# A change to a kernel

A Trainium2 kernel in raw Bass. Each change is traced through the code before it is run; then its result is given, and at the end why.

## The inputs

From the reference program:

~~~python
kernel_name = 'mk_flamingo_gated_d4_seqx_r8_5355d6'
~~~

The reference program's inputs, by name, type and shape:

~~~text
x: float32 [2, 256, 512]
ctx_4096: float32 [2, 512, 512]
g_xattn: float32 [4]
g_ffn: float32 [4]
L0_xattn_Wq: float32 [512, 4096]
L0_xattn_Wk: float32 [512, 512]
L0_xattn_Wv: float32 [512, 512]
L0_xattn_Wo: float32 [4096, 512]
L0_ffn_W_org: float32 [512, 512]
L0_ffn_lora_down: float32 [8, 512, 64]
L0_ffn_lora_up: float32 [8, 64, 512]
L0_ffn_lora_keys: float32 [8, 128]
L0_ffn_Wq: float32 [128, 512]
L1_xattn_Wq: float32 [1536, 512]
L1_xattn_Wk: float32 [384, 512]
L1_xattn_Wv: float32 [384, 512]
L1_xattn_Wo: float32 [512, 1536]
L1_ffn_route_w: float32 [8, 512]
L1_ffn_A: float32 [8, 16, 512]
L1_ffn_Bw: float32 [8, 512, 16]
L2_xattn_Wq: float32 [512, 512]
L2_xattn_Wk: float32 [512, 128]
L2_xattn_Wv: float32 [512, 128]
L2_xattn_Wo: float32 [512, 512]
L2_ffn_gate_w: float32 [1376, 512]
L2_ffn_up_w: float32 [1376, 512]
L2_ffn_down_w: float32 [512, 1376]
L2_ffn_gate_a: float32 [16, 512]
L2_ffn_gate_b: float32 [1376, 16]
L2_ffn_up_a: float32 [16, 512]
L2_ffn_up_b: float32 [1376, 16]
L2_ffn_down_a: float32 [16, 1376]
L2_ffn_down_b: float32 [512, 16]
L3_xattn_x1_scale: float32 [1]
L3_xattn_x1_zp: float32 [1]
L3_xattn_x2_scale: float32 [1]
L3_xattn_x2_zp: float32 [1]
L3_ffn_w_gate: float32 [1376, 512]
L3_ffn_w_up: float32 [1376, 512]
L3_ffn_w_down: float32 [512, 1376]
~~~

## The kernel

This version passes the check below. Parts that the changes do not touch are left out, as marked.

~~~python
from contextlib import ExitStack
import concourse.bass as bass
from concourse import mybir
ALU = mybir.AluOpType
ACT = mybir.ActivationFunctionType
AX = mybir.AxisListType
F32 = mybir.dt.float32
F32R = mybir.dt.float32r
BF16 = mybir.dt.bfloat16
U32 = mybir.dt.uint32
U16 = mybir.dt.uint16
F8 = mybir.dt.float8e4
P = 128
D = 512
KT = D // P
B = 2
ROWS = 512
RT = ROWS // P
CTX = 512
S = CTX + ROWS // B
VT = S // P
HI, LO = 0, 1
PAIRS = ((HI, HI), (HI, LO), (LO, HI))
FH = 1376
FT = -(-FH // P)
FPAD = FT * P
QCH = 3 * FT
MXB = 32
NQ = D // MXB
# ... lines 30 to 33 left out
class Count:
    def __init__(self, sem):
        self.sem, self.n, self.it, self.per = sem, 0, None, 0
    def enter(self, it, per):
        self.it, self.per, self.base, self.n = it, per, self.n, 0
    def leave(self, trips):
        assert self.n == self.per, (self.sem, self.n, self.per)
        self.n, self.it = self.base + trips * self.per, None
    def at(self, n):
        return n if self.it is None else self.it * self.per + (self.base + n)
    def inc(self, instruction):
        instruction.then_inc(self.sem, 1)
        self.n += 1
        return self.n
    def wait(self, engine, n=None):
        engine.wait_ge(self.sem, self.at(self.n if n is None else n))
class Attention:
    def __init__(self, tag, heads, kv, hd, tiles, first_tile, before):
# ... lines 52 to 54 left out
        self.pairs = self.items // 2
        self.scale = float(hd) ** -0.5
# ... lines 57 to 110 left out
        count.update({n: self.items for n in ("scores", "nmax", "exps", "turned", "pT_hi", "pT")})
        count.update({n: self.pairs for n in ("pv", "oT_hi", "oT")})
        self.before = before.after if before else dict.fromkeys(count, 0)
        self.after = {n: self.before[n] + count[n] for n in count}
A0 = Attention("l0", 32, 4, 128, (2, 5, 8, 11, 18, 21, 24, 27), 0, None)
A1 = Attention("l1", 16, 4, 96, (2, 5, 10), 8, A0)
def build(nc, t, out):
    with ExitStack() as ctx:
        sems = {}
        def sem(name):
            if name not in sems:
                sems[name] = ctx.enter_context(nc.semaphore(name))
            return sems[name]
        def sb(name, shape, dt=F32, scope=ctx):
            return scope.enter_context(nc.sbuf_tensor(name, shape, dt))
        ps = ctx.enter_context(nc.psum_tensor("ps", [P, 8, 512], F32))
        w3gu = nc.dram_tensor("w3gu", (2, FPAD, D), BF16, kind="Internal").ap()
        w3d = nc.dram_tensor("w3d", (D, FPAD), BF16, kind="Internal").ap()
# ... lines 129 to 141 left out
        dve_seq = Count(sem("dve_seq"))
# ... lines 143 to 197 left out
        with ExitStack() as grp:
# ... lines 199 to 201 left out
            top = sb("top", [P, RT, 1], F32, grp)
# ... lines 203 to 227 left out
        wguT = sb("wguT", [P, 2, KT, FPAD], BF16)
        wdT = sb("wdT", [P, FT, D], BF16)
        identb = sb("identb", [P, P], BF16)
        amax = sb("amax", [P, 3, 64])
        minv = sb("minv", [P, 64])
# ... lines 233 to 242 left out
        peak2 = sb("peak2", [P, 3, 64, 2], BF16)
# ... lines 244 to 254 left out
        with ExitStack() as grp:
# ... lines 256 to 258 left out
            me = sb("me", [P, FPAD], F32, grp)
            mh = sb("mh", [P, FPAD], F32, grp)
            h8 = sb("h8", [P, FPAD], F8, grp)
            x8 = sb("x8", [P, D], F8, grp)
            hq = sb("hq", [P, 2, FPAD], BF16, grp)
# ... lines 264 to 270 left out
        def add_to_x(r, b, gate, counter):
            nc.vector.scalar_tensor_tensor(x[:, r, :], bank(b), tg[:, gate:gate + 1], x[:, r, :],
                                           ALU.mult, ALU.add).then_inc(counter, 1)
        def ln_first_dve(v):
            v.wait_ge(sem("x_loaded"), 16)
            for r in range(RT):
                dve_seq.inc(nc.vector.bn_stats(stat[:, r, :], x[:, r, :]))
            dve_seq.wait(v)
            for r in range(RT):
                dve_seq.inc(nc.vector.bn_aggr(mv[:, r, :], stat[:, r, :]))
# ... lines 281 to 283 left out
            for r in range(RT):
                nc.vector.tensor_scalar(xn[:, r, :], x[:, r, :], mv[:, r, 0:1], rstd[:, r:r + 1],
                                        ALU.subtract, ALU.mult).then_inc(sem("rows_ready"), 1)
        def ln_row(s, r):
            return 1 + RT * (s - 1) + r + 1
        def ln_row_variance(v, s, r, counter, value):
# ... lines 290 to 292 left out
            dve_seq.inc(nc.vector.bn_stats(stat[:, r, :], x[:, r, :]))
            dve_seq.wait(v)
            dve_seq.inc(nc.vector.bn_aggr(mv[:, r, :], stat[:, r, :]))
            dve_seq.wait(v)
            nc.vector.tensor_scalar(vare[:, r:r + 1], mv[:, r, 1:2], 1e-5, None, ALU.add).then_inc(sem("ln_var"), 1)
        def ln_row_out(v, s, r):
            v.wait_ge(sem("ln_rstd"), ln_row(s, r))
            nc.vector.tensor_scalar(xn[:, r, :], x[:, r, :], mv[:, r, 0:1], rstd[:, r:r + 1],
                                    ALU.subtract, ALU.mult).then_inc(sem("rows_ready"), 1)
# ... lines 302 to 317 left out
        def turn_row(pe, u, r):
# ... lines 319 to 324 left out
            last.then_inc(sem("turned"), 1)
# ... lines 326 to 335 left out
        def turn_act(a, u, plain=False, which=range(RT)):
            for r in which:
                a.wait_ge(sem("turned"), RT * u + r + 1)
# ... lines 339 to 341 left out
        def turn_dve(v, u, which=range(RT)):
# ... lines 343 to 348 left out
        EXP = 0x7F800000
        def blocks(ap):
            return ap.rearrange("p (b c) -> p b c", c=MXB)
        def per_block(ap):
            return ap.unsqueeze(2).to_broadcast([ap.shape[0], ap.shape[1], MXB])
# ... lines 354 to 356 left out
        def att_sp(sp, A, u, between=None):
# ... lines 358 to 363 left out
            def store_weights(n):
                sp.wait_ge(sem("w3_done"), n * 4 + 4)
                gate_up = w3gu.rearrange("w (f p) n -> p f w n", p=P)
                down = w3d.rearrange("(k p) (f c) -> p f k c", p=P, c=P)
                sp.dma_start(gate_up[:, n],
# ... lines 369 to 402 left out
        def att_pool(g, A, layer_norm):
            def round_weights(n):
                g.wait_ge(sem("w3_step"), n * 3 + 3)
                nc.gpsimd.tensor_tensor(w3turn[:], one[:], one[:], ALU.mult)
# ... lines 407 to 414 left out
                nc.gpsimd.tensor_tensor(blocks(w3o[:]), blocks(w3o[:]), per_block(w3scale[:]),
                                        ALU.mult).then_inc(sem("w3_done"), 1)
            for j, entry in enumerate(A.stream):
                w, h, part = entry
                n = KT * A.hd
                if w == "k":
                    dst, src = wk[:, :, 0:n], raw[:, j % 2, 0:n]
                    att_wait(g, A, "w_full", A.place["K", h - 1, 1] if h else 0)
                elif w == "v":
                    dst, src = wv[:, :, part * n:(part + 1) * n], raw[:, j % 2, 0:n]
                    att_wait(g, A, "w_full", A.place["V", h - 2, 5] if h else 0)
                elif w == "q":
                    dst, src = wq[:, h % 2, :, 0:n], raw[:, j % 2, 0:n]
                    att_wait(g, A, "w_full", A.place["Q", h - 2, 0] if h >= 2 else 0)
                else:
                    dst, src = wo[0:A.hd, h % 2], raw[0:A.hd, j % 2, :]
                    att_wait(g, A, "w_full", A.place["O", h - 2, RT - 1] if h >= 2 else 0)
                att_wait(g, A, f"raw{j % 2}", 16 * (j // 2 + 1))
                nc.gpsimd.tensor_tensor(dst[:, HI], src, one[0:src.shape[0], :].to_broadcast(src.shape),
                                        ALU.mult).then_inc(sem("att_split_hi"), 1)
                att_wait(g, A, "split_hi", j + 1)
                nc.gpsimd.tensor_tensor(dst[:, LO], src, dst[:, HI].bitcast(F32),
# ... lines 437 to 448 left out
        def att_pe(pe, A, u):
            hd = A.hd
            vv = values_of[A]
            def wait(name, n):
                att_wait(pe, A, name, n)
            def job(what):
# ... lines 455 to 464 left out
                elif kind == "V":
                    wait("split", A.split["v", h, 1])
                    batch, j = divmod(c, 3)
                    for i in range(2):
                        for k in range(KT):
                            for xp, wp in PAIRS:
                                if j < 2:
                                    lo = batch * CTX + (2 * j + i) * P
                                    keys = ctxT[:, xp, k, lo:lo + P]
                                else:
                                    lo = batch * (ROWS // B) + i * P
                                    keys = xT[:, xp, k, lo:lo + P]
# ... lines 477 to 498 left out
            def scores(n):
# ... lines 500 to 507 left out
                if n >= 2:
                    wait("exps", n - 1)
                sc = ps[:, 2 * (n % 2):2 * (n % 2) + 2, :].rearrange("p a c -> p (a c)")
                for lo, hi in ((0, 512), (512, S)):
                    for qp, kp in PAIRS:
                        last = nc.tensor.matmul(sc[:, lo:hi], qT[0:hd, h % 2, qp, r * P:(r + 1) * P],
                                                kT[0:hd, kp, b, lo:hi], start=(qp, kp) == PAIRS[0],
                                                stop=(qp, kp) == PAIRS[-1])
                last.then_inc(sem("att_scores"), 1)
            def turn(m):
                wait("exps", m + 1)
                wait("pT", m)
                for j in range(VT):
                    last = nc.tensor.transpose(ps[:, 4 + j // 3, (j % 3) * P:(j % 3 + 1) * P],
                                               prob[:, m % 3, j * P:(j + 1) * P], ident[:])
                last.then_inc(sem("att_turned"), 1)
# ... lines 524 to 555 left out
            for n, inner, end in A.steps:
# ... lines 557 to 560 left out
                if 2 <= n < A.items + 2:
                    turn(n - 2)
# ... lines 563 to 580 left out
        def att_act(a, A, gate):
            hd = A.hd
            def wait(name, n):
                att_wait(a, A, name, n)
            def job(what):
# ... lines 586 to 588 left out
                to, src = projected(A, what, HI)
                scale = {"K": 1.0, "Q": A.scale, "V": tg[:, gate:gate + 1]}[what[0]]
                nc.scalar.activation(to, src, ACT.Copy, scale=scale).then_inc(sem("att_w_hi"), 1)
            def turned(m):
                wait("turned", m + 1)
                if m >= 4:
                    wait("pv", m // 2 - 1)
                nc.scalar.activation(turned_p(m, HI), ps[:, 4:6, 0:S // 2].rearrange(
                    "p a (j c) -> p a j c", j=3), ACT.Copy).then_inc(sem("att_pT_hi"), 1)
            def exponentials(n):
                wait("nmax", n + 1)
                if n >= 3:
                    wait("turned", n - 2)
# ... lines 602 to 606 left out
            for n, inner, end in A.steps:
# ... lines 608 to 612 left out
                if 2 <= n < A.items + 2:
                    turned(n - 2)
# ... lines 615 to 624 left out
        def att_dve(v, A, gate):
            hd = A.hd
            def wait(name, n):
                att_wait(v, A, name, n)
            def job(what):
                kind, h, c = what
                if kind == "O":
# ... lines 632 to 635 left out
                    nc.vector.scalar_tensor_tensor(x[:, c, :], bank(A.bank[what]), rden[:, n:n + 1], x[:, c, :],
                                                   ALU.mult, ALU.add).then_inc(sem("att_w"), 1)
                    return
                wait("w_hi", A.hi_place[what])
                to, src = projected(A, what, LO)
                hi, _ = projected(A, what, HI)
                if kind == "K":
                    nc.vector.tensor_tensor(to, src, hi.bitcast(F32), ALU.subtract).then_inc(sem("att_w"), 1)
                else:
                    scale = A.scale if kind == "Q" else tg[:, gate:gate + 1]
                    nc.vector.scalar_tensor_tensor(to, src, scale, hi.bitcast(F32), ALU.mult,
                                                   ALU.subtract).then_inc(sem("att_w"), 1)
            def block_maxima(n):
                v.wait_ge(sem("w3_raw"), n * 16 + 16)
                nc.vector.tensor_reduce(w3amax[:], blocks(w3in[:]), AX.X, ALU.max,
                                        apply_absolute_value=True).then_inc(sem("w3_small"), 1)
# ... lines 652 to 654 left out
                nc.vector.tensor_scalar(w3inv[:].bitcast(U32), w3amax[:].bitcast(U32), EXP, EXP,
                                        ALU.bitwise_and, ALU.bitwise_xor).then_inc(sem("w3_small"), 1)
                nc.vector.tensor_scalar(w3amax[:].bitcast(U32), w3amax[:].bitcast(U32), EXP, None,
                                        ALU.bitwise_and).then_inc(sem("w3_small"), 1)
            def scale_weights(n):
# ... lines 660 to 662 left out
                nc.vector.scalar_tensor_tensor(blocks(w3y[:]), blocks(w3in[:]), 2.0, per_block(w3inv[:]), ALU.mult,
                                               ALU.mult).then_inc(sem("w3_scaled"), 1)
            def step_of_weights(n):
                v.wait_ge(sem("w3_scaled"), n + 1)
                nc.vector.tensor_scalar(w3a[:].bitcast(U32), w3y[:].bitcast(U32), EXP, None,
                                        ALU.bitwise_and).then_inc(sem("w3_step"), 1)
                nc.vector.tensor_scalar(w3scale[:], w3amax[:], 0.25, None, ALU.mult).then_inc(sem("w3_step"), 1)
                v.wait_ge(sem("w3_step"), n * 3 + 2)
                nc.vector.tensor_scalar(w3a[:], w3a[:], 1.0, RNE * 0.5, ALU.max, ALU.mult).then_inc(sem("w3_step"), 1)
            for what in A.first:
                job(what)
            for n, inner, end in A.steps:
                if n < A.items:
                    wait("scores", n + 1)
                    sc = ps[:, 2 * (n % 2):2 * (n % 2) + 2, :].rearrange("p a c -> p (a c)")
                    nc.vector.tensor_reduce(nmax[:, n % 32:n % 32 + 1], sc[:, 0:S], AX.X, ALU.max,
# ... lines 679 to 681 left out
                if n % RT == 0 and RT <= n <= A.items:
                    wait("exps", n)
# ... lines 684 to 777 left out
        def mlp0_act(a):
            a.wait_ge(sem("f0_small"), 1)
            nc.scalar.activation(qc[:], bank(0, B), ACT.Copy,
                                 scale=1.0 / (ROWS // B) * float(P) ** -0.5).then_inc(sem("f0_qc"), 1)
# ... lines 782 to 784 left out
        def mlp0_dve(v):
            v.wait_ge(sem("xT_hi"), RT * 2)
            nc.vector.tensor_reduce(msum[:], xTf[:].rearrange("p k (b n) -> p k b n", b=B), AX.X,
                                    ALU.add).then_inc(sem("f0_msum"), 1)
            v.wait_ge(sem("f0_small"), 2)
            nc.vector.tensor_reduce(soft[:, 8:9], bank(1, 8, B), AX.X, ALU.max,
                                    negate=True).then_inc(sem("f0_nmax"), 1)
            v.wait_ge(sem("f0_exp"), 1)
            dve_seq.inc(nc.vector.reciprocal(soft[:, 10:11], soft[:, 9:10]))
            dve_seq.wait(v)
            nc.vector.tensor_scalar(coef[:], soft[:, 0:8], soft[:, 10:11], None, ALU.mult).then_inc(sem("f0_coef"), 1)
# ... lines 796 to 801 left out
            for k in range(KT):
                v.wait_ge(sem("f0_h"), k + 1)
                for b in range(B):
                    nc.vector.tensor_scalar(hT[:, k, b * 256:(b + 1) * 256], ps[:, k, b * 256:(b + 1) * 256],
                                            spread[:, k, b:b + 1], None, ALU.mult).then_inc(sem("f0_hT"), 1)
# ... lines 807 to 838 left out
        def mlp1_dve(v):
            for e in range(8):
                last = nc.vector.memset(order8[:, e:e + 1], float(8 - e))
            dve_seq.inc(last)
            logits = ps[:, 4:8, P:P + 8]
            v.wait_ge(sem("f1_h"), 1)
            dve_seq.inc(nc.vector.tensor_reduce(top[:], logits, AX.X, ALU.max))
            dve_seq.wait(v)
            dve_seq.inc(nc.vector.tensor_tensor(hit[:], logits, top[:].to_broadcast([P, RT, 8]), ALU.is_equal))
            dve_seq.wait(v)
            dve_seq.inc(nc.vector.tensor_tensor(hit[:], hit[:], order8[:].unsqueeze(1).to_broadcast([P, RT, 8]),
                                                ALU.mult))
            dve_seq.wait(v)
            dve_seq.inc(nc.vector.tensor_reduce(best[:], hit[:], AX.X, ALU.max))
            dve_seq.wait(v)
            dve_seq.inc(nc.vector.tensor_tensor(hit[:], hit[:], best[:].to_broadcast([P, RT, 8]), ALU.is_equal))
            dve_seq.wait(v)
            dve_seq.inc(nc.vector.tensor_tensor(hit[:], hit[:], top[:].to_broadcast([P, RT, 8]), ALU.mult))
            dve_seq.wait(v)
            for r in range(RT):
                nc.vector.tensor_tensor(wh[:, r, :].rearrange("p (e n) -> p e n", e=8),
                                        ps[:, 4 + r, 0:P].rearrange("p (e n) -> p e n", e=8),
                                        hit[:, r, :].unsqueeze(2).to_broadcast([P, 8, 16]),
                                        ALU.mult).then_inc(sem("f1_wh"), 1)
# ... lines 863 to 868 left out
        def att2_split_pool(g, w, given, name, n):
            g.wait_ge(sem(name), 16)
            nc.gpsimd.tensor_tensor(w[:, HI], given[:], one[:].unsqueeze(2).to_broadcast(given.shape),
                                    ALU.mult).then_inc(sem("l2_w_hi"), 1)
# ... lines 873 to 1062 left out
        def q_slots(r, slot):
            return qrow[:, r].rearrange("p c (a n) -> p c a n", a=2)[:, :, :, slot * L2D:(slot + 1) * L2D]
        def k_slots(c, slot):
            return krow[:, 2 * c:2 * c + 2].rearrange("p t g n -> p (t g) n")[:, :, slot * L2D:(slot + 1) * L2D]
        def kv_part(c, lo):
            return bank(KV_BANK[c]).rearrange("p (t w n) -> p t w n", t=2, n=L2D)[:, :, lo * L2KV:(lo + 1) * L2KV, :]
        def att2_kv_act(a, c):
            a.wait_ge(sem("l2_kv_full"), c + 1)
            for slot in range(2):
                nc.scalar.activation(rounded(krow[:, 2 * c:2 * c + 2, :, slot * L2D:(slot + 1) * L2D]),
# ... lines 1073 to 1075 left out
        def att2_rows_act(a):
            for r in range(RT):
                a.wait_ge(sem("l2_qrow_full"), r + 1)
                for slot in (0, 2):
                    nc.scalar.activation(rounded(q_slots(r, slot)), by_head(bank(4 + r)), ACT.Copy,
                                         scale=float(L2D) ** -0.5).then_inc(sem("l2_qrow_hi"), 1)
# ... lines 1082 to 1124 left out
                    shifted(g + 1, 0)
                if i == 6 and g + 1 < G2:
                    shifted(g + 1, 1)
                if i == 7 and g + 2 < G2:
                    queries(g + 2, 1)
            outputs(G2 - 1)
        def att2_kv_dve(v, c):
            v.wait_ge(sem("l2_kv_hi"), c + 1)
            nc.vector.tensor_tensor(rounded(krow[:, 2 * c:2 * c + 2, :, 2 * L2D:3 * L2D]), kv_part(c, 0),
                                    krow[:, 2 * c:2 * c + 2, :, 0:L2D], ALU.subtract).then_inc(sem("l2_kv"), 1)
        def att2_dve(v):
            for r in range(RT):
                v.wait_ge(sem("l2_qrow_hi"), 2 * (r + 1))
                nc.vector.scalar_tensor_tensor(rounded(q_slots(r, 1).rearrange("p c a n -> p (c a) n")),
                                               bank(4 + r).rearrange("p (h n) -> p h n", h=L2H),
                                               float(L2D) ** -0.5,
                                               q_slots(r, 0).rearrange("p c a n -> p (c a) n"),
                                               ALU.mult, ALU.subtract).then_inc(sem("l2_qrow"), 1)
            def shift(n):
                g, i = divmod(n, N2)
                p, r, hh = pe_row(i)
                v.wait_ge(sem("l2_scores"), n + 1)
                at_ = 64 * hh + L2K
                nc.vector.tensor_reduce(qrow[:, r, 2 * g + p, at_:at_ + 1], bank(n % 2), AX.X, ALU.max,
                                        negate=True).then_inc(sem("l2_nmax"), 1)
            def rows(g):
                v.wait_ge(sem("l2_rows_full"), g + 1)
                out_rows = bank(6).rearrange("p (m n) -> p m n", n=32)
                nc.vector.reciprocal(rden2[:], out_rows[:, :, L2D]).then_inc(sem("l2_rden"), 1)
                v.wait_ge(sem("l2_rden"), g + 1)
                nc.vector.tensor_tensor(
                    xn[:, :, g * 64:(g + 1) * 64].rearrange("p r (c n) -> p r c n", c=4),
                    bank(6).rearrange("p (r c n) -> p r c n", r=RT, c=4)[:, :, :, 0:L2D],
                    rden2[:].rearrange("p (r c) -> p r c", r=RT).unsqueeze(3).to_broadcast([P, RT, 4, L2D]),
                    ALU.mult).then_inc(sem("l2_rows"), 1)
            v.wait_ge(sem("l2_pads"), 5)
            for n in range(AHEAD2):
                shift(n)
            for n in range(STEPS2):
                g, i = divmod(n, T2)
                for m in (AHEAD2 + 2 * n, AHEAD2 + 2 * n + 1):
                    if m < G2 * N2:
                        shift(m)
                if i == 3 and g:
                    rows(g - 1)
            rows(G2 - 1)
            v.wait_ge(sem("l2_rows"), G2)
            v.sem_inc(sem("rows_ready"), RT)
        def att2_out_dve(v):
            for r in range(RT):
                v.wait_ge(sem("l2_out"), r + 1)
# ... lines 1176 to 1204 stand in the diff
            sp.wait_ge(sem("l2_kv_full"), 4)
            for j in range(3):
                sp.dma_start(f2raw[:, j], t["f2_w"][j]).then_inc(sem(f"f2_raw{j}"), 16)
            for c in range(3):
                sp.dma_start(f2gb[32 * c:32 * c + 32], t["f2_gb"].rearrange("j r (w n) -> r j w n", w=2)).then_inc(
                    sem("f2_gb"), 16)
            sp.dma_start(f2a_raw[:], t["f2_a"].rearrange("(k p) n -> p k n", p=P)).then_inc(sem("f2_a"), 16)
        def mlp2_sp(sp):
            sp.wait_ge(sem("layer_done"), 5)
            sp.dma_start(f2db[:], t["f2_db"]).then_inc(sem("f2_db"), 16)
            sp.dma_start(sz[:], t["l3_sz"].partition_broadcast(P)).then_inc(sem("l3_sz"), 16)
            sp.dma_start(ctxn[:], t["ctx"].rearrange("(c p) n -> p c n", p=P)).then_inc(sem("l3_ctx"), 16)
            sp.wait_ge(sem("w3_stored"), 32 * FT)
            for j in range(3, FT):
                sp.wait_ge(sem("f2_wg"), j - 2)
                sp.wait_ge(sem("f2_wd"), j - 2)
                sp.dma_start(f2raw[:, j % 3], t["f2_w"][j]).then_inc(sem(f"f2_raw{j % 3}"), 16)
                if j in (4, 5):
                    sp.dma_start_transpose(wguT[:, j - 4], w3gu[j - 4]).then_inc(sem("m3_wT"), 16)
                if j == 6:
                    sp.dma_start_transpose(wdT[:], w3d).then_inc(sem("m3_wT"), 16)
        def f2_loads(j):
            return j // 3 * 16 + 16
        def f2_split_lo(g, part, n):
            lo, hi = W_COLS[part]
            g.wait_ge(sem(f"f2_{part}_hi"), n + 1)
            nc.gpsimd.tensor_tensor(f2w[:, n % 2, LO, lo:hi], f2raw[:, n % 3, lo:hi],
                                    f2w[:, n % 2, HI, lo:hi].bitcast(F32), ALU.subtract).then_inc(
                                        sem(f"f2_{part}"), 1)
        def mlp2_early_pool(g):
            flat = "p j w n -> p (j w n)"
            g.wait_ge(sem("f2_gb"), 48)
            g.wait_ge(sem("l2_k3T"), 2 * G2)
            nc.gpsimd.tensor_tensor(f2gb3[:].rearrange(flat), f2gb[:].rearrange(flat),
                                    one[0:96, :].to_broadcast([96, FT * 2 * P]), ALU.mult).then_inc(sem("f2_gb_hi"), 1)
            g.wait_ge(sem("f2_gb_hi"), 1)
            nc.gpsimd.tensor_tensor(f2gb3[64:96].rearrange(flat), f2gb[64:96].rearrange(flat),
                                    f2gb3[64:96].rearrange(flat).bitcast(F32), ALU.subtract).then_inc(sem("f2_gb_lo"), 1)
            g.wait_ge(sem("f2_gb_lo"), 1)
            for n in range(2):
                f2_split_lo(g, "wg", n)
                f2_split_lo(g, "wd", n)
        def mlp2_pool(g):
            g.wait_ge(sem("layer_done"), 5)
            nc.gpsimd.memset(identb[:], 0.0).then_inc(sem("constb"), 1)
            nc.gpsimd.memset(pick[:], 0.0).then_inc(sem("constb"), 1)
            nc.gpsimd.memset(unshift[:], -(RNE + 128.0)).then_inc(sem("constb"), 1)
            g.wait_ge(sem("constb"), 3)
            nc.gpsimd.memset(pick[:, 32:33], 1.0).then_inc(sem("constb"), 1)
            nc.gpsimd.affine_select(out=identb[:], in_=identb[:], compare_op=ALU.not_equal, fill=1.0, base=0,
# ... lines 1255 to 1266 left out
        def mlp2_pe(pe):
# ... lines 1268 to 1278 left out
            def gate_up(j):
                pe.wait_ge(sem("f2_wg"), j + 1)
                for w in range(2):
                    if j:
                        pe.wait_ge(sem(("f2_e", "f2_h")[w]), j)
                    for k in range(KT):
                        for wp, xp in PAIRS:
                            nc.tensor.matmul(bank(4 + w), f2w[:, j % 2, wp, w * D + k * P:w * D + (k + 1) * P],
                                             xT[:, xp, k, :], start=(k == 0 and (wp, xp) == PAIRS[0]), stop=False)
                    if j == 0 and w == 0:
                        pe.wait_ge(sem("f2_aT_lo"), 1)
                        pe.wait_ge(sem("f2_gb_lo"), 1)
                    nc.tensor.matmul(bank(4 + w), f2gb3[:, j, w, :], f2aT[:],
                                     start=False, stop=True).then_inc(sem(("f2_gate", "f2_up")[w]), 1)
# ... lines 1293 to 1304 left out
            gate_up(0)
            for j in range(1, FT):
                gate_up(j)
# ... lines 1308 to 1317 left out
        def f2_split_hi(a, part, n):
            lo, hi = W_COLS[part]
# ... lines 1320 to 1325 left out
            nc.scalar.activation(f2w[:, n % 2, HI, lo:hi], f2raw[:, n % 3, lo:hi],
# ... lines 1327 to 1334 left out
        def mlp2_act(a):
            a.wait_ge(sem("f2_a"), 16)
            a.wait_ge(sem("layer_done"), 5)
            nc.scalar.activation(thrice(f2a[:, HI]), f2a_raw[:].unsqueeze(2).to_broadcast([P, KT, 3, 32]),
                                 ACT.Copy).then_inc(sem("f2_a_hi"), 1)
        def mlp2_loop_act(a):
            a.wait_ge(sem("f2_aT_full"), 1)
            nc.scalar.activation(f2aT[:], bank(7, 512, 96), ACT.Copy).then_inc(sem("f2_aT"), 1)
            def exps(j):
                a.wait_ge(sem("f2_gate"), j + 1)
                nc.scalar.activation(fe[:], bank(4), ACT.Silu).then_inc(sem("f2_e"), 1)
# ... lines 1346 to 1349 left out
            exps(0)
            for j in range(FT):
# ... lines 1352 to 1357 left out
                if j + 1 < FT:
                    exps(j + 1)
# ... lines 1360 to 1366 left out
        def mlp2_split_dve(v):
            v.wait_ge(sem("f2_a_hi"), 1)
            nc.vector.memset(zeros[:].bitcast(F32), 0.0)
            nc.vector.tensor_tensor(thrice(f2a[:, LO]), f2a_raw[:].unsqueeze(2).to_broadcast([P, KT, 3, 32]),
                                    thrice(f2a[:, HI]).bitcast(F32), ALU.subtract).then_inc(sem("f2_a_split"), 1)
        def consts3_dve(v):
            v.wait_ge(sem("l3_sz"), 16)
            two = sz[:].rearrange("p (a b) -> p a b", b=2)
            dve_seq.inc(nc.vector.reciprocal(inv[:], two[:, :, 0]))
            dve_seq.inc(nc.vector.tensor_scalar(zc[:, 0:2], two[:, :, 1], -1.0, 128.0, ALU.mult, ALU.add))
            dve_seq.inc(nc.vector.tensor_tensor(zc[:, 2:3], sz[:, 0:1], sz[:, 2:3], ALU.mult))
            dve_seq.wait(v)
            dve_seq.inc(nc.vector.tensor_tensor(zc[:, 2:3], zc[:, 2:3], tg[:, 6:7], ALU.mult))
            dve_seq.inc(nc.vector.memset(zrow[:], 0.0))
            dve_seq.wait(v)
            dve_seq.inc(nc.vector.tensor_scalar(zrow[0:1, 0:1], zc[0:1, 0:1], 1.0, None, ALU.mult))
            dve_seq.inc(nc.vector.tensor_scalar(zrow[32:33, 0:1], zc[32:33, 0:1], float(D), None, ALU.mult))
            dve_seq.inc(nc.vector.tensor_scalar(zrow[32:33, 1:2], zc[32:33, 1:2], 1.0, None, ALU.mult))
            dve_seq.wait(v)
            v.sem_inc(sem("l3_consts"), 1)
        def quantise_context(v, stage):
            if stage == 0:
                v.wait_ge(sem("l3_ctx"), 16)
                dve_seq.inc(nc.vector.tensor_scalar(ctxn[:], ctxn[:], inv[:, 1:2], sz[:, 3:4], ALU.mult, ALU.add))
            if stage == 1:
                dve_seq.wait(v)
                dve_seq.inc(nc.vector.tensor_scalar(ctxn[:], ctxn[:], 0.0, 255.0, ALU.max, ALU.min))
# ... lines 1394 to 1397 left out
        def mlp2_dve(v):
# ... lines 1399 to 1401 left out
            for j in range(FT):
# ... lines 1403 to 1406 left out
                nc.vector.tensor_tensor(fh[:], bank(5), fe[:], ALU.mult).then_inc(sem("f2_h"), 1)
# ... lines 1408 to 1435 left out
        def att3_pe(pe):
            def turn(r):
                pe.wait_ge(sem("l3_q1"), r + 1)
                for k in range(KT):
                    last = nc.tensor.transpose(bank(r)[:, k * P:(k + 1) * P], xn[:, r, k * P:(k + 1) * P], ident[:])
                last.then_inc(sem("b_turned"), 1)
# ... lines 1442 to 1455 left out
            turn(0)
            for r in range(RT):
                if r + 1 < RT:
                    turn(r + 1)
                product(r)
                zero_points(r)
        def ln_small_act(a, s, r):
            at_ = (s - 6) * RT + r
            a.wait_ge(sem("ln_var"), ln_row(s, r))
            act_seq.inc(nc.scalar.activation(lnt[:, 0, at_:at_ + 1], mv[:, r, 0:1], ACT.Copy, scale=-1.0))
            a.wait_ge(sem("ln_rstd"), ln_row(s, r))
            return [lnt[:, n, at_:at_ + 1] for n in range(3)]
        def att3_row_act(a, r):
            minus_mean, scale, shift = ln_small_act(a, 6, r)
            act_seq.inc(nc.scalar.activation(scale, rstd[:, r:r + 1], ACT.Copy, scale=inv[:, 0:1]))
            act_seq.wait(a)
            act_seq.inc(nc.scalar.activation(shift, minus_mean, ACT.Identity, scale=scale, bias=sz[:, 1:2]))
            act_seq.wait(a)
            nc.scalar.activation(xn[:, r, :], x[:, r, :], ACT.Relu, scale=scale, bias=shift).then_inc(sem("l3_y"), 1)
# ... lines 1475 to 1478 left out
            a.wait_ge(sem("l3_sum"), r + 1)
            nc.scalar.activation(rowz[:, r, :], bank(r, P, 33), ACT.Identity,
                                 bias=zrow[:, 0:1]).then_inc(sem("l3_rowz"), 1)
        def norm3_row_act(a, r):
            minus_mean, scale, shift = ln_small_act(a, 7, r)
            act_seq.wait(a)
            act_seq.inc(nc.scalar.activation(shift, minus_mean, ACT.Copy, scale=rstd[:, r:r + 1]))
            act_seq.wait(a)
            nc.scalar.activation(xn[:, r, :], x[:, r, :], ACT.Identity, scale=rstd[:, r:r + 1],
                                 bias=shift).then_inc(sem("l3_xn"), 1)
        def att3_act(a):
            att3_row_act(a, 0)
            att3_row_act(a, 1)
            att3_turned_act(a, 0)
            att3_row_act(a, 2)
            att3_turned_act(a, 1)
            att3_row_act(a, 3)
            att3_turned_act(a, 2)
            norm3_row_act(a, 0)
            att3_turned_act(a, 3)
            norm3_row_act(a, 1)
        def att3_out_dve(v, r):
            v.wait_ge(sem("l3_out"), r + 1)
            nc.vector.scalar_tensor_tensor(x[:, r, :], bank(out_banks[r]), zc[:, 2:3], x[:, r, :], ALU.mult,
                                           ALU.add).then_inc(sem("l3_added"), 1)
            ln_row_variance(v, 7, r, sem("l3_added"), r + 1)
        def flat(b, n=FPAD):
            return ps[:, b:b + 3, :].rearrange("p a c -> p (a c)")[:, 0:n]
        def down_banks(r):
            return (7, 7) if r < RT - 1 else (1, 0)
        def mlp3_pe(pe):
            def turn(r):
                pe.wait_ge(sem("m3_xq"), r + 1)
                for k in range(KT):
                    last = nc.tensor.transpose(bank(6, 256).bitcast(BF16)[:, k * P:(k + 1) * P],
                                               q1b[:, r, k * P:(k + 1) * P], identb[:])
                last.then_inc(sem("m3_xturned"), 1)
            def gate_up(r):
                pe.wait_ge(sem("m3_xT"), r + 1)
                for w in range(2):
                    if r:
                        pe.wait_ge(sem(("m3_e", "m3_h")[w]), r)
                    else:
                        pe.wait_ge(sem("l3_rowz"), RT - 1 + w)
                        if w:
                            pe.wait_ge(sem("l3_added"), RT)
                    for lo in range(0, FPAD, 512):
                        hi = min(lo + 512, FPAD)
                        for k in range(KT):
                            last = nc.tensor.matmul(flat(3 * w)[:, lo:hi], xqT[:, k, r * P:(r + 1) * P],
                                                    wguT[:, w, k, lo:hi], start=(k == 0), stop=(k == KT - 1))
                    last.then_inc(sem(("m3_gate", "m3_up")[w]), 1)
            def down(r):
                pe.wait_ge(sem("m3_hq"), r + 1)
                if 0 < r < RT - 1:
                    pe.wait_ge(sem("m3_added"), r)
                second, result = down_banks(r)
                for j in range(FT):
                    if j == 8 and r == RT - 1:
                        pe.wait_ge(sem("m3_hq"), RT + 1)
                    last = nc.tensor.transpose(bank((6, second)[j // 8]).bitcast(BF16)[:, (j % 8) * P:(j % 8 + 1) * P],
                                               hq[:, r % 2, j * P:(j + 1) * P], identb[:])
                    if j == 7 or j == FT - 1:
                        last.then_inc(sem("m3_hturned"), 1)
                if r < RT - 1:
                    pe.wait_ge(sem("m3_hT"), 2 * r + 2)
                for j in range(FT):
                    if r == RT - 1 and j in (0, 8):
                        pe.wait_ge(sem("m3_hT"), 2 * r + 1 + j // 8)
                    last = nc.tensor.matmul(bank(result), hqT[:, j, :], wdT[:, j, :], start=(j == 0),
# ... lines 1549 to 1563 stand in the diff
                nc.scalar.activation(xqT[:, :, r * P:(r + 1) * P],
                                     bank(6, 256).bitcast(BF16).rearrange("p (k c) -> p k c", k=KT),
                                     ACT.Copy).then_inc(sem("m3_xT"), 1)
            def exps(r):
                a.wait_ge(sem("m3_gate"), r + 1)
                if r:
                    a.wait_ge(sem("m3_h"), r)
                nc.scalar.activation(me[:], flat(0), ACT.Silu, scale=16.0).then_inc(sem("m3_e"), 1)
            turned(0)
            norm3_row_act(a, 2)
            exps(0)
# ... lines 1575 to 1589 stand in the diff
            def quantise_row(r):
                v.wait_ge(sem("l3_xn"), r + 1)
                mx_fp6(v, q1b[:, r, :], xn[:, r, :], x8[:], 2, [(0, D, "m3_xq")])
            def hidden(r):
                v.wait_ge(sem("m3_e"), r + 1)
                v.wait_ge(sem("m3_up"), r + 1)
# ... lines 1596 to 1604 stand in the diff
                                               ALU.add).then_inc(sem("m3_added"), 1)
            att3_out_dve(v, 1)
            quantise_row(0)
# ... lines 1608 to 1623 stand in the diff
            sp.dma_start(ctxraw[:, :, 0:CTX], context[:, :, 0:CTX]).then_inc(sem("ctx_loaded0"), 16)
            sp.dma_start(x[:], t["x"].rearrange("(r p) d -> p r d", p=P)).then_inc(sem("x_loaded"), 16)
            sp.dma_start(ctxraw[:, :, CTX:B * CTX], context[:, :, CTX:B * CTX]).then_inc(sem("ctx_loaded1"), 16)
            sp.dma_start(gates[:], t["gates"].partition_broadcast(P)).then_inc(sem("gates_loaded"), 16)
            att_sp(sp, A0, 0, lambda: mlp0_early_sp(sp))
            mlp0_sp(sp)
            att_sp(sp, A1, 2)
            mlp1_sp(sp)
            att2_sp(sp)
            mlp2_early_sp(sp)
            mlp2_sp(sp)
            rows = out.rearrange("(r p) d -> p r d", p=P)
            for r in range(RT):
                sp.wait_ge(sem("m3_added"), r + 1)
                sp.dma_start(rows[:, r, :], x[:, r, :]).then_inc(sem("stored"), 16)
            sp.wait_ge(sem("stored"), RT * 16)
        @block.gpsimd
        def _(g):
            nc.gpsimd.memset(ident[:], 0.0).then_inc(sem("const"), 1)
            nc.gpsimd.memset(neghalf[:], -0.5).then_inc(sem("const"), 1)
            nc.gpsimd.memset(one[:], 1.0).then_inc(sem("const"), 1)
            g.wait_ge(sem("const"), 3)
            nc.gpsimd.affine_select(out=ident[:], in_=ident[:], compare_op=ALU.not_equal, fill=1.0, base=0,
                                    pattern=[[-1, P]], channel_multiplier=1).then_inc(sem("const"), 1)
            def before_output_weights():
                ln_first_pool(g)
                g.wait_ge(sem("ctx_split"), 2)
            att_pool(g, A0, before_output_weights)
            ln_pool(g, 1)
            mlp0_pool(g)
            att_pool(g, A1, lambda: ln_pool(g, 2))
            ln_pool(g, 3)
            att2_pool(g)
            ln_pool(g, 4)
            att2_keys_pool(g)
            mlp2_early_pool(g)
            ln_pool(g, 5)
# ... lines 1661 to 1666 stand in the diff
            mlp0_pe(pe)
            att_pe(pe, A1, 2)
            mlp1_pe(pe)
            att2_pe(pe)
            att2_out_pe(pe)
            turn_pe(pe, 6)
            mlp2_pe(pe)
            att3_pe(pe)
            mlp3_pe(pe)
        @block.scalar
        def _(a):
            for b in range(B):
                a.wait_ge(sem(f"ctx_loaded{b}"), 16)
                nc.scalar.activation(ctxT[:, HI, :, b * CTX:(b + 1) * CTX], ctxraw[:, :, b * CTX:(b + 1) * CTX],
                                     ACT.Copy).then_inc(sem("ctx_hi"), 1)
            a.wait_ge(sem("gates_loaded"), 16)
            nc.scalar.activation(tg[:], gates[:], ACT.Tanh).then_inc(sem("gates_ready"), 1)
            turn_act(a, 0)
            att_act(a, A0, 0)
            a.wait_ge(sem("w3_stored"), 32 * A0.stored)
            turn_act(a, 1, plain=True)
            mlp0_act(a)
            turn_act(a, 2)
            att_act(a, A1, 2)
            a.wait_ge(sem("w3_stored"), 32 * A1.stored)
            turn_act(a, 3, plain=True)
            att2_kv_act(a, 0)
            mlp1_act(a)
            att2_kv_act(a, 1)
            att2_kv_act(a, 2)
            turn_act(a, 4, which=range(2))
            att2_kv_act(a, 3)
            turn_act(a, 4, which=range(2, RT))
            att2_rows_act(a)
            mlp2_early_act(a)
            turn_act(a, 5, plain=True)
            mlp2_act(a)
            turn_act(a, 6)
            mlp2_loop_act(a)
            att3_act(a)
            mlp3_act(a)
        @block.vector
        def _(v):
            def split_context(b):
                cols = slice(b * CTX, (b + 1) * CTX)
                v.wait_ge(sem("ctx_hi"), b + 1)
                nc.vector.tensor_tensor(ctxT[:, LO, :, cols], ctxraw[:, :, cols], ctxT[:, HI, :, cols].bitcast(F32),
                                        ALU.subtract).then_inc(sem("ctx_split"), 1)
            split_context(0)
            ln_first_dve(v)
            split_context(1)
# ... lines 1718 to 1737 left out
def layouts(i):
    import numpy as np
    def per_head(w, n):
        d = w.shape[1] // n
        return w.reshape(KT, P, n, d).transpose(2, 1, 0, 3).reshape(n, P, KT * d)
    a = {k: np.asarray(v) for k, v in i.items()}
    def pad(w):
        z = np.zeros(w.shape[:-1] + (FPAD,), w.dtype)
# ... lines 1746 to 1749 left out
    def rows(w):
        return pad(w).T.reshape(FT, P, w.shape[0])
# ... lines 1752 to 1790 left out
def kernel(**inputs):
# ... lines 1792 to 1796 left out
    for name, a in layouts(inputs).items():
        arrays[f"in_{name}"] = a
        t[name] = nc.dram_tensor(f"in_{name}", a.shape, _mybir.dt.from_np(a.dtype), kind="ExternalInput").ap()
# ... lines 1800 to 1803 left out
~~~

## The check

Each version is built for the chip and then run in the instruction-level simulator with its race detector on. The run must end, and the outputs must be finite and agree with the reference within bounds. A version can fail by a data race, a semaphore race, a deadlock, NaN or inf, wrong values, a read of memory that it has not written, or a refusal by the build. The simulator fills memory that was never written with NaN and refuses most reads of bytes that still belong to an earlier tile. The race detector takes semaphore waits and drains, with what follows from them, as order. Queue order serves between TensorE's matmuls and transposes, except in the row-tile case below; on another engine it does not order a compute instruction's write after an earlier compute instruction's read, whatever the distance. It also counts as data races, when nothing orders them, two engines on one PSUM bank and 32-partition quadrant, reads included; two matmuls from different row tiles of one tiling mode into one bank and quadrant; and two Pool instructions in which different Q7 cores both read or both write the same 16 partitions, the cores being counted from each operand's start partition. A wait on an engine's compute instruction covers its earlier compute instructions. Most reads of SBUF or PSUM bytes last written under another tensor's name are refused, padding included.

## Change 1, to the kernel above

~~~diff
--- before.py
+++ after.py
@@ -1176,29 +1176,39 @@
                 add_to_x(r, 4 + r, 4, sem("added"))
                 ln_row_dve(v, 5, r, sem("added"), 2 * RT + r + 1)
         SHIFT = 6
+        def pairs(ap):
+            return ap.rearrange("p (b i j) -> p b i j", i=MXB // 2, j=2)
+        def block_scale(slot, lo, hi):
+            return peak2[:, slot, lo // MXB:hi // MXB, :].unsqueeze(2).to_broadcast([P, (hi - lo) // MXB, MXB // 2, 2])
+        def mx_maxima(v, src, slot):
+            dve_seq.inc(nc.vector.tensor_reduce(amax[:, slot, 0:src.shape[1] // MXB], blocks(src), AX.X, ALU.max,
+                                                apply_absolute_value=True))
+            dve_seq.wait(v)
+        def mx_scales(v, nb, slot):
+            peak = amax[:, slot, 0:nb]
+            dve_seq.inc(nc.vector.tensor_scalar(peak, peak, 2.0 ** -100, None, ALU.max))
+            dve_seq.wait(v)
+            dve_seq.inc(nc.vector.tensor_scalar(minv[:, 0:nb].bitcast(U32), peak.bitcast(U32), EXP, EXP,
+                                                ALU.bitwise_and, ALU.bitwise_xor))
+            high = peak.bitcast(U16).rearrange("p (b h) -> p b h", h=2)[:, :, 1:2].to_broadcast([P, nb, 2])
+            dve_seq.inc(nc.vector.tensor_scalar(peak2[:, slot, 0:nb, :].bitcast(U16), high, EXP >> 16, None,
+                                                ALU.bitwise_and))
+            dve_seq.wait(v)
+        def mx_round(v, out, src, q8, lo, hi):
+            top = 7.5 * 2.0 ** -SHIFT
+            dve_seq.inc(nc.vector.scalar_tensor_tensor(blocks(q8[:, lo:hi]), blocks(src[:, lo:hi]), 2.0 ** (1 - SHIFT),
+                                                       per_block(minv[:, lo // MXB:hi // MXB]), ALU.mult, ALU.mult,
+                                                       saturate=False))
+            dve_seq.wait(v)
+            return nc.vector.tensor_scalar(out[:, lo:hi], q8[:, lo:hi], top, -top, ALU.min, ALU.max)
         def mx_fp6(v, out, src, q8, slot, parts):
             nb = src.shape[1] // MXB
-            peak = amax[:, slot]
-            top = 7.5 * 2.0 ** -SHIFT
-            def step(ins):
-                dve_seq.inc(ins)
+            mx_maxima(v, src, slot)
+            mx_scales(v, nb, slot)
+            for lo, hi, ready in parts:
+                dve_seq.inc(mx_round(v, out, src, q8, lo, hi))
                 dve_seq.wait(v)
-            def pairs(ap):
-                return ap.rearrange("p (b i j) -> p b i j", i=MXB // 2, j=2)
-            step(nc.vector.tensor_reduce(peak[:, 0:nb], blocks(src), AX.X, ALU.max, apply_absolute_value=True))
-            step(nc.vector.tensor_scalar(peak[:, 0:nb], peak[:, 0:nb], 2.0 ** -100, None, ALU.max))
-            dve_seq.inc(nc.vector.tensor_scalar(minv[:, 0:nb].bitcast(U32), peak[:, 0:nb].bitcast(U32), EXP, EXP,
-                                                ALU.bitwise_and, ALU.bitwise_xor))
-            high = peak[:, 0:nb].bitcast(U16).rearrange("p (b h) -> p b h", h=2)[:, :, 1:2].to_broadcast([P, nb, 2])
-            step(nc.vector.tensor_scalar(peak2[:, slot, 0:nb, :].bitcast(U16), high, EXP >> 16, None,
-                                         ALU.bitwise_and))
-            for lo, hi, ready in parts:
-                b = slice(lo // MXB, hi // MXB)
-                scale = peak2[:, slot, b, :].unsqueeze(2).to_broadcast([P, (hi - lo) // MXB, MXB // 2, 2])
-                step(nc.vector.scalar_tensor_tensor(blocks(q8[:, lo:hi]), blocks(src[:, lo:hi]), 2.0 ** (1 - SHIFT),
-                                                    per_block(minv[:, b]), ALU.mult, ALU.mult, saturate=False))
-                step(nc.vector.tensor_scalar(out[:, lo:hi], q8[:, lo:hi], top, -top, ALU.min, ALU.max))
-                nc.vector.tensor_tensor(pairs(out[:, lo:hi]), pairs(out[:, lo:hi]), scale,
+                nc.vector.tensor_tensor(pairs(out[:, lo:hi]), pairs(out[:, lo:hi]), block_scale(slot, lo, hi),
                                         ALU.mult).then_inc(sem(ready), 1)
         W_COLS = {"wg": (0, 2 * D), "wd": (2 * D, 3 * D + 16)}
         def mlp2_early_sp(sp):
@@ -1549,15 +1559,14 @@
                                             stop=(j == FT - 1))
                 last.then_inc(sem("m3_out"), 1)
             pe.wait_ge(sem("m3_wT"), 3 * 16)
-            turn(0)
-            gate_up(0)
-            turn(1)
-            gate_up(1)
+            for r in range(RT - 1):
+                turn(r)
+                gate_up(r)
             for r in range(RT):
                 down(r)
-                if r + 2 < RT:
-                    turn(r + 2)
-                    gate_up(r + 2)
+                if r + 3 < RT:
+                    turn(r + 3)
+                    gate_up(r + 3)
         def mlp3_act(a):
             def turned(r):
                 a.wait_ge(sem("m3_xturned"), r + 1)
@@ -1575,15 +1584,17 @@
             norm3_row_act(a, 3)
             turned(1)
             exps(1)
+            turned(2)
+            exps(2)
             for r in range(RT):
                 for n, lo, hi in ((0, 0, 8), (1, 8, FT)):
                     a.wait_ge(sem("m3_hturned"), 2 * r + n + 1)
                     nc.scalar.activation(hqT[:, lo:hi, :].rearrange("p j c -> p (j c)"),
                                          bank((6, down_banks(r)[0])[n]).bitcast(BF16)[:, 0:(hi - lo) * P],
                                          ACT.Copy).then_inc(sem("m3_hT"), 1)
-                if r + 2 < RT:
-                    turned(r + 2)
-                    exps(r + 2)
+                if r + 3 < RT:
+                    turned(r + 3)
+                    exps(r + 3)
         H_PARTS = [(0, 8 * P, "m3_hq"), (8 * P, FPAD, "m3_hq")]
         def layer3_dve(v):
             dve_seq.inc(nc.vector.tensor_scalar(gate16[:], tg[:, 7:8], 16.0, None, ALU.mult))
@@ -1596,9 +1607,19 @@
                 nc.vector.scalar_tensor_tensor(mh[:], me[:], 16.0, flat(3), ALU.mult,
                                                ALU.mult).then_inc(sem("m3_h"), 1)
                 v.wait_ge(sem("m3_h"), r + 1)
+                mx_maxima(v, mh[:], r % 2)
+            def hidden_round(r):
                 if r >= 2:
                     v.wait_ge(sem("m3_hturned"), 2 * (r - 1))
-                mx_fp6(v, hq[:, r % 2], mh[:], h8[:], r % 2, H_PARTS if r == RT - 1 else [(0, FPAD, "m3_hq")])
+                mx_scales(v, FPAD // MXB, r % 2)
+                if r < RT - 1:
+                    mx_round(v, hq[:, r % 2], mh[:], h8[:], 0, FPAD).then_inc(sem("m3_h8"), 1)
+                    return
+                for lo, hi, ready in H_PARTS:
+                    dve_seq.inc(mx_round(v, hq[:, r % 2], mh[:], h8[:], lo, hi))
+                    dve_seq.wait(v)
+                    nc.vector.tensor_tensor(pairs(hq[:, r % 2, lo:hi]), pairs(hq[:, r % 2, lo:hi]),
+                                            block_scale(r % 2, lo, hi), ALU.mult).then_inc(sem(ready), 1)
             def add(r):
                 v.wait_ge(sem("m3_out"), r + 1)
                 nc.vector.scalar_tensor_tensor(x[:, r, :], bank(down_banks(r)[1]), gate16[:], x[:, r, :], ALU.mult,
@@ -1608,16 +1629,25 @@
             att3_out_dve(v, 2)
             att3_out_dve(v, 3)
             quantise_row(1)
+            quantise_row(2)
             hidden(0)
-            quantise_row(2)
+            hidden_round(0)
             hidden(1)
+            quantise_row(3)
+            hidden_round(1)
+            hidden(2)
             add(0)
-            quantise_row(3)
-            hidden(2)
+            hidden_round(2)
+            hidden(3)
             add(1)
-            hidden(3)
+            hidden_round(3)
             add(2)
             add(3)
+        def mlp3_pool(g):
+            for r in range(RT - 1):
+                g.wait_ge(sem("m3_h8"), r + 1)
+                nc.gpsimd.tensor_tensor(pairs(hq[:, r % 2]), pairs(hq[:, r % 2]), block_scale(r % 2, 0, FPAD),
+                                        ALU.mult).then_inc(sem("m3_hq"), 1)
         @block.sync
         def _(sp):
             context = t["ctxT"].rearrange("(k p) n -> p k n", p=P)
@@ -1661,6 +1691,7 @@
             mlp2_pool(g)
             ln_pool(g, 6)
             ln_pool(g, 7)
+            mlp3_pool(g)
         @block.tensor
         def _(pe):
             att_pe(pe, A0, 0)
~~~

### Trace

1. The hunks in order.
 - `mx_fp6` is split into `mx_maxima` (writes `amax[:, slot]`), `mx_scales` (`amax`, `minv`, `peak2[:, slot]`) and `mx_round` (`q8`, `out`). Helper `pairs` moves outward, and a new helper `block_scale` replaces the inline `scale`.
 - `mlp3_pe`: turn and gate_up run for rows 0, 1, 2 before `down(0)`. Row 3 follows `down(0)`. Banks 0 to 7; semaphores `m3_xq`, `m3_xT`, `m3_e`, `m3_h`, `m3_hq`, `m3_added`.
 - `mlp3_act`: `turned(2)` and `exps(2)` come before the loop, row 3 after loop trip 0.
 - `hidden` ends at the maxima. New `hidden_round` scales and rounds. Rows 0 to 2 increment a new semaphore `m3_h8`; row 3 keeps two parts on `m3_hq`.
 - The DVE order changes: `quantise_row(2)` and `(3)` move.
 - New `mlp3_pool` multiplies `hq[:, r % 2]` by `peak2` for rows 0 to 2 and increments `m3_hq`. It is called after `ln_pool(g, 7)`.

2. Helper arithmetic. FPAD = 11 * 128 = 1408, so there are 44 blocks, within 64. Hidden rows use slots 0 and 1, `quantise_row` uses slot 2. The operations and constants match those removed: maxima, floor at 2^-100, exponent flip, `peak2`, round, clamp, multiply. The waits also match: one after the maxima, one after the floor, one after the `minv`/`peak2` pair, one after the fp8 write. For `quantise_row` one remains after the clamp, so values are unchanged there.

3. Does `quantise_row(3)`, placed between `hidden(1)` and `hidden_round(1)`, spoil state? `hidden(1)` leaves its maxima in `amax[:, 1]`; `quantise_row(3)` writes `amax[:, 2]`, `peak2[:, 2]`, `x8` and `minv`. `hidden_round(1)` recomputes `minv` from `amax[:, 1]` through `mx_scales(v, FPAD // MXB, r % 2)`. The earlier `minv` read was followed by `dve_seq.wait(v)`. Nothing is lost.

4. `h8`: the clamp of row 0 reads it and only increments `m3_h8`. Row 1's `mx_round` writes it again. In between, `hidden(1)` increments `m3_h` and executes `v.wait_ge(sem("m3_h"), r + 1)`, which covers earlier Vector instructions. The same holds before rows 2 and 3. `mh` is read by the fp8 step, which is waited for before the next `hidden` writes it.

5. Pool operands: `hq` and `peak2` are BF16 in SBUF, legal for GpSimd, and PSUM is not touched. The shapes are [P, 44, 16, 2] on both sides. `peak2` was written before the clamp, and `g.wait_ge(sem("m3_h8"), r + 1)` covers it.

6. Does row 2 overwrite what Pool row 0 reads? `mx_scales` for row 2 writes `peak2[:, 0]` after `v.wait_ge(sem("m3_hturned"), 2 * (r - 1))`, value 2. Those increments come from `down(0)`, which waited for `m3_hq` >= 1. Whether that 1 can only be Pool's: the first DVE increment of `m3_hq` is in `hidden_round(3)`, behind `m3_hturned` >= 4, so yes. For row 3 the value is 4, from `down(1)`, which waited for `m3_hq` >= 2. `hq` slots follow the same chains.

7. Bank 6 on PE. `turn(1)` follows `gate_up(0)`, which waits for `m3_xT` >= 1; `turn(2)` follows `m3_xT` >= 2; `down(0)` follows `m3_xT` >= 3. `turn(3)` follows `pe.wait_ge(sem("m3_hT"), 2 * r + 2)` = 2, so ScalarE has emptied banks 6 and 7. `down(1)` follows `m3_xT` >= 4. Banks 0-2 and 3-5 in `gate_up(r)` wait for `m3_e` and `m3_h` >= r. Bank 7 in `down(1)` waits for `m3_added` >= 1.

8. Deadlock? `hidden(0)` now sits behind `quantise_row(2)`, which needs `l3_xn` 3 from `norm3_row_act(a, 2)`. That is behind `turned(0)`, which needs only `turn(0)` and `quantise_row(0)`. `exps(0)` needs `gate_up(0)`.
 `exps(2)` needs `m3_h` 2 from `hidden(1)`, which needs `m3_up` 2 and `m3_e` 2. `down(0)` needs Pool row 0, which needs `hidden_round(0)`. `add(0)` needs `down(0)`; before it, `hidden(2)` needs `gate_up(2)`, issued before `down(0)`.
 `gate_up(3)` needs `m3_xq` 4 and `m3_h` 3, both issued before `add(0)`. `hidden(3)` needs `exps(3)`, after ACT trip 0. `down(1)` needs `m3_added` 1, `down(2)` needs `m3_added` 2 from `add(1)`, which precedes `hidden_round(3)`. No cycle appears.

9. Counting `m3_hq`: Pool adds 1 for rows 0, 1, 2; DVE adds 2 in row 3. PE waits for 1, 2, 3, 4 and then `RT + 1` = 5. The total is right, but two engines now write this semaphore. Can DVE's first increment arrive before Pool's third?
 DVE after `hidden_round(2)`: `hidden(3)` waits for `m3_e` 4 and `m3_up` 4, which need `gate_up(3)`, issued before `down(1)`. `add(1)` waits for `m3_out` 2, from `down(1)`. `hidden_round(3)` waits for `m3_hturned` 4, also `down(1)`.
 `down(1)` needs only `m3_hq` >= 2. None of these waits depends on Pool's row 2 multiply, whose only tie to DVE is that it starts after `m3_h8` >= 3.

10. Followed to the reader: after Pool row 1 the count is 2. PE reaches `down(2)` with `pe.wait_ge(sem("m3_hq"), r + 1)` = 3. Pool row 2 gives an increment, and so does the first part of `hidden_round(3)` via `then_inc(sem(ready), 1)`. They are unordered, so either can meet the wait for 3. If DVE's comes first, `down(2)` transposes `hq[:, 0]` while Pool is still multiplying it. The wait for 4 in `down(3)` has the same ambiguity.
 Does `m3_added` >= 2 in `down(2)` help? `add(1)` precedes `hidden_round(3)`, so it orders nothing against Pool. In the old version every `m3_hq` increment was DVE's, in order, so this is new.

11. Weighed: buffers, banks and progress hold. The one fault is `m3_hq`, shared by Pool row 2 and DVE row 3 with no order between them. Typical timing would probably let Pool win and give right values, but a detector that works on ordering should object at the wait for 3. The possible early read of `hq[:, 0]` is a consequence of it. The forecast is a semaphore race.

Verdict before the run: it fails with a semaphore race (chance of passing: 6 in 100).

### Result

The version failed with a semaphore race.

~~~text
SemaphoreRace: DVE (I-16644) increments semaphore 160:m3_hq from 3 to 4 and is not ordered after PE (I-11355)'s wait for it >= 3, which can be met by Pool (I-1220) (incremented it to 3) and also by this update: on hardware the wait may pass after either.
~~~

## Trying a fix

Step 10 found it: DVE's increment of `m3_hq` from 3 to 4 is the first part of `hidden_round(3)`, Pool's to 3 is row 2, and PE's wait is in `down(2)`. DVE must wait for Pool's third increment before adding its own, which also settles the wait for 4.

~~~diff
--- before.py
+++ after.py
@@ -1616,4 +1616,5 @@
                     mx_round(v, hq[:, r % 2], mh[:], h8[:], 0, FPAD).then_inc(sem("m3_h8"), 1)
                     return
+                v.wait_ge(sem("m3_hq"), RT - 1)
                 for lo, hi, ready in H_PARTS:
                     dve_seq.inc(mx_round(v, hq[:, r % 2], mh[:], h8[:], lo, hi))
~~~

DVE's two increments now follow Pool's three, so the waits for 1 to 3 count only Pool's and those for 4 and 5 end on DVE's. An increment ordered after the counted ones is safe. The new wait cannot close a cycle: Pool row 2 needs only `m3_h8` >= 3, issued by `hidden_round(2)`. The total stays 5. The remaining risk is a second fault, hidden so far, in the reordered rows. Chance of passing: 91 in 100.

The patched version passed the check.

The pass confirms that the new wait orders Vector's increments behind Pool's, a cure for the semaphore race; the patched version was not run on a chip. It gives up the overlap of Pool's row 2 multiply with row 3's first rounding. A wait just before the first row 3 multiply would order the increments too. On "Pool row 2 needs only `m3_h8` >= 3": it also stands behind `ln_pool(g, 7)` in Pool's program. The body of `ln_pool` is among the lines left out, so for that part the absence of a cycle rests on the run that passed.

## Why change 1 failed

The rule comes from how a wait for at least a count works. Where every increment is by 1, as here, an increment that it did not count is safe only when ordered after the wait, or after the increments that the wait counted. Before the change every increment of `m3_hq` was Vector's, in order.

A chip is exposed too: the failing code lets `down(2)` transpose `hq[:, 0]` while Pool is still multiplying it. How often that would happen is not run.

The trace in hindsight. The verdict before the run was right, and steps 9 and 10 decided it. The recount agrees: 3 Pool increments plus 2 from Vector give 5, with waits for 1, 2, 3, 4 and 5. The guess in step 11 that Pool would probably come first fits the one order that the message reports, and says nothing of how often.

The patched version keeps the orders of steps 3 to 8 for `minv`, `h8`, `peak2`, bank 6 and progress, and adds one wait on Vector, so those doubts are settled for the simulator only. The early read of `hq[:, 0]` and the ambiguous wait for 4 are gone from it, although both engines still increment `m3_hq`.

To carry over. When part of a row loop's work moves to another engine, list every engine that increments the handoff semaphore. For each wait, check that a later engine's increment cannot stand in for the one it needs; otherwise order that increment after the wait, or after the increments that the wait is meant to count, or give the last row its own semaphore.
